# Layer with masked self-attention, latent cross-attention and a 32-expert feed-forward

A Trainium2 kernel in raw Bass, and a series of changes to it. Each change is traced through the code, then its result is given.

The kernel handles 2048 tokens as four blocks of 512: `over_blocks` peels the first and last block around a hardware loop, and `over_groups` then runs the eight expert groups two at a time, in 24 steps per pass. The tensor engine multiplies into the eight banks of `ps`, and `split_matmuls` uses a high and a low part of each operand to keep precision. ACT copies out high parts and applies the table functions, the vector engine forms low parts, norms, softmax and routing, the Pool engine takes other subtractions, and the sync engine issues the loads and stores. Order between the engines comes from explicit semaphores with counts per block, tile or step. `Own` counts the vector engine's own steps, so that `need()` waits for all of them before a dependent instruction.

## The inputs

The reference program's inputs, by name, type and shape:

~~~text
x: float32 [32, 64, 256]
ctx_512: float32 [32, 64, 64]
L0_attn_Wq: float32 [256, 256]
L0_attn_Wk: float32 [256, 256]
L0_attn_Wv: float32 [256, 256]
L0_attn_Wg: float32 [256, 256]
L0_attn_Wp: float32 [256, 256]
L0_xattn_Wq: float32 [2048, 256]
L0_xattn_w_kc_q: float32 [16, 128, 192]
L0_xattn_w_kc_kv: float32 [16, 128, 64]
L0_xattn_W_qr: float32 [16, 192, 64]
L0_xattn_W_kr: float32 [16, 64, 64]
L0_xattn_Wo: float32 [256, 2048]
L0_ffn_gate_weight: float32 [32, 256]
L0_ffn_gate_up_proj: float32 [32, 192, 256]
L0_ffn_down_proj: float32 [32, 256, 96]
L0_ffn_layer_alpha: float32 []
~~~

## The kernel

This version passes the check below. Parts that the changes do not touch are left out, as marked.

~~~python
from contextlib import ExitStack
import numpy as np
import concourse.bass as bass
from concourse import mybir
F32 = mybir.dt.float32
F32R = mybir.dt.float32r
I32 = mybir.dt.int32
ALU = mybir.AluOpType
ACT = mybir.ActivationFunctionType
AX = mybir.AxisListType.X
P = 128
D = 256
KC = D // P
SEQ = 64
TOKENS = 32 * SEQ
TILES = 4
BT = TILES * P
BLOCKS = TOKENS // BT
SEQS = BT // SEQ
PAIRS = 8
DC = 64
DQ = 192
HALF = DQ // 2
EXPERTS = 32
INTER = 96
TOPK = 8
TAU = 0.05
GROUP = 4
ROWS = GROUP * INTER // P
SHARE = INTER // ROWS
GROUPS = EXPERTS // GROUP
GW = GROUP * INTER
LN_EPS = 1e-5
RMS_EPS = float(np.finfo(np.float32).eps)
RSQRT_SEED = 1597463007.0
def build(nc, a, out, c_dram):
    ctx = ExitStack()
    sb = lambda stack, name, shape, dt=F32: stack.enter_context(nc.sbuf_tensor(name, shape, dt))
    sem = lambda name: ctx.enter_context(nc.semaphore(name))
# ... lines 40 to 70 left out
    alpha = sb(att, "alpha", [P, 1])
    small = sb(att, "small", [P, 160])
    stats = sb(att, "stats", [P, TILES, 6])
    rt = sb(att, "rt", [P, 4, TILES, EXPERTS])
    top = sb(att, "top", [P, TILES, TOPK])
    rs = sb(att, "rs", [P, 8, TILES])
    ss = small[:, 0:4]
    nt = small[:, 12:24].rearrange("p (k t) -> p k t", t=4)
    mv = small[:, 4:12].rearrange("p (t c) -> p t c", c=2)
    mx = small[:, 24:56].rearrange("p (k h) -> p k h", h=16)
    sm = small[:, 56:88].rearrange("p (k h) -> p k h", h=16)
    neg = small[:, 88:89]
    qT, kT, gT = qkgv[:, 0:2], qkgv[:, 2:4], qkgv[:, 4:6]
    v = qkgv[:, 6:8].rearrange("p a (t d) -> p (a t) d", d=D)
    e = prod[:, 0:4, :].rearrange("p (k a) n -> p k (a n)", k=2)
    flat = roped[:, :, :, :].rearrange("p a b n -> p (a b n)")
    at = flat[:, 0:2048].rearrange("p (k r s) -> p k r s", k=2, s=P)
    ct = flat[:, 2048:3072].rearrange("p (r s) -> p r s", s=P)
    raw_wq = lq[:, :, :].rearrange("p r n -> p (r n)").rearrange("p (h c) -> p h c", h=16)
    raw_kcq = flat.rearrange("p (h q) -> p h q", h=16)
    x2f = x2T_all[:, :, :].rearrange("p c n -> p (c n)")
    l_qr = x2f[:, 0:3072].rearrange("p (r t n) -> p r t n", r=PAIRS, t=3)
    r_kr = x2f[:, 3072:4096].rearrange("p (r n) -> p r n", r=PAIRS)
    raw_wo = x2f.rearrange("p (h n) -> p h n", h=16)
    raw_kv = prod[:, 0:2, :].rearrange("p a n -> p (a n)").rearrange("p (h d) -> p h d", h=16)
    raw_w = [prod[:, i, :].rearrange("p (c n) -> p c n", n=D) for i in range(2, 6)]
    att.close()
    ffn = ExitStack()
# ... lines 99 to 118 left out
    GU = KC * 2 * GW
    def gate_up(w, kc, gu, j):
        o = (kc * 2 + gu) * GW + j * P
        return w[:, o:o + P]
    def down(w, j, m):
        o = GU + j * D + m * P
        return w[:, o:o + P]
    ps = ctx.enter_context(nc.psum_tensor("ps", [P, 8, 512], F32))
    bank = lambda i: ps[:, i, :]
    LOGITS = ps[:, 7, KC * P:KC * P + TILES * EXPERTS]
    LAST_LOGITS = ps[:, 4, 0:TILES * EXPERTS]
    s_ident, s_tables = sem("ident_loaded"), sem("tables_loaded")
    s_const, s_raw0, s_raw1, s_raw2, s_raw3 = map(sem, ("const_loaded", "raw_w_loaded", "raw_a_loaded", "raw_m_loaded", "raw_u_loaded"))
    s_whi, s_wlo = sem("w_hi_ready"), sem("w_lo_ready")
    s_zero = sem("zeros_ready")
    s_aps, s_ahi, s_alo = sem("a_in_psum"), sem("a_hi_ready"), sem("a_lo_ready")
    s_mps, s_m = sem("m_in_psum"), sem("m_ready")
    s_ups, s_u = sem("u_in_psum"), sem("u_ready")
    s_xb, s_xbfree = sem("x_loaded"), sem("x_buffer_free")
    s_kv, s_kvfree = sem("kv_loaded"), sem("kv_buffer_free")
    s_ss = sem("square_sums_ready")
    s_xn = sem("xn_ready")
# ... lines 141 to 164 left out
    s_fload = [sem("even_expert_weights_loaded"), sem("odd_expert_weights_loaded")]
    s_fhi, s_flo = sem("expert_weights_hi"), sem("expert_weights_lo")
    s_ctp, s_cT, s_cdram = sem("cT_in_psum"), sem("cT_ready"), sem("cT_stored")
    s_cb = [[sem(f"routing_rows_{w}_{n}_loaded") for n in range(BLOCKS)] for w in range(2)]
    s_yhi, s_ylo = sem("y_hi_ready"), sem("y_lo_ready")
    s_g, s_up = sem("gate_in_psum"), sem("up_in_psum")
    s_sg, s_su, s_hc = sem("silu_ready"), sem("silu_up_ready"), sem("hidden_ready")
    s_hhi, s_hlo = sem("hidden_hi_ready"), sem("hidden_lo_ready")
    s_d, s_acc = sem("down_step_done"), sem("accumulated")
    s_ft, s_scale, s_res, s_out = sem("ffn_out_in_psum"), sem("final_scale_ready"), sem("result_ready"), sem("result_stored")
    class Own:
        def __init__(self, eng, s):
            self.eng, self.s, self.n = eng, s, 0
        def step(self, ins):
            ins.then_inc(self.s, 1)
            self.n += 1
            return self.n
        def need(self, n=None):
            self.eng.wait_ge(self.s, self.n if n is None else n)
        def restart(self):
            self.need()
            self.eng.sem_clear(self.s)
            self.n = 0
    def split_matmuls(pe, dst, l_hi, l_lo, r_hi, r_lo, first, last, check=False):
        pe.matmul(dst, l_hi, r_hi, start=first, stop=False, skip_group_check=check)
        pe.matmul(dst, l_hi, r_lo, start=False, stop=False, skip_group_check=check)
        return pe.matmul(dst, l_lo, r_hi, start=False, stop=last, skip_group_check=check)
    def rsqrt(dve, own, value, y, t):
        own.need()
        own.step(dve.tensor_scalar(y.bitcast(I32), value.bitcast(I32), -0.5, RSQRT_SEED, ALU.mult, ALU.add))
        for _ in range(4):
            own.need()
            own.step(dve.tensor_tensor(t, y, y, ALU.mult))
            own.need()
            own.step(dve.scalar_tensor_tensor(out=t, in0=t, scalar=-0.5, in1=value, op0=ALU.mult, op1=ALU.mult))
            own.need()
            own.step(dve.scalar_tensor_tensor(out=y, in0=t, scalar=1.5, in1=y, op0=ALU.add, op1=ALU.mult))
    STEPS = 2 * BLOCKS * ROWS
    NB = 2 * BLOCKS
    def place(k):
        return k // (BLOCKS * ROWS) % 2, k // ROWS % BLOCKS, k % ROWS
    cols = lambda n: slice(n * BT, (n + 1) * BT)
    def over_groups(eng, body):
        body(0, True, False)
        with eng.Fori(0, GROUPS // 2 - 2) as i:
            body(i + 1, False, False)
        body(GROUPS // 2 - 1, False, True)
    C_BANKS = (6, 7, 5, 4)
# ... lines 213 to 221 left out
    def cT_out(act, n):
        act.wait_ge(s_q, 24 * BLOCKS)
        act.wait_ge(s_ctp, n + 1)
        act.activation(cT[0:EXPERTS, cols(n)], ps[0:EXPERTS, C_BANKS[n], :], ACT.Copy).then_inc(s_cT, 1)
    def y_hi_out(act, n):
        src = x2T[:] if n == LAST else x2T_all[:, :, cols(n)]
        if n == LAST:
            act.wait_ge(s_x2T, 4 * BLOCKS)
        else:
            act.wait_ge(s_q, 24 * BLOCKS)
            act.wait_ge(s_kept, 32 * LAST + 1)
        act.activation(y_hi[:, :, cols(n)], src, ACT.Copy).then_inc(s_yhi, 1)
    def y_lo_out(pool, n):
        src = x2T[:] if n == LAST else x2T_all[:, :, cols(n)]
        pool.wait_ge(s_yhi, n + 1)
        pool.tensor_tensor(y_lo[:, :, cols(n)], src, y_hi[:, :, cols(n)].bitcast(F32), ALU.subtract).then_inc(s_ylo, 1)
    def f_hi_out(act, w, part):
        s = slice(part * 768, (part + 1) * 768)
        act.activation(f_hi[:, w, s], f_raw[:, w, s], ACT.Copy).then_inc(s_fhi, 1)
    def f_lo_out(pool, w, g):
        pool.wait_ge(s_fhi, g * 3 + 3)
        pool.tensor_tensor(f_lo[:, w], f_raw[:, w], f_hi[:, w].bitcast(F32), ALU.subtract).then_inc(s_flo, 1)
    def h_lo_out(eng, done, k, used=True):
        eng.wait_ge(s_hhi, done + 1)
        if used:
            eng.wait_ge(s_d, done - 2)
        if eng is nc.gpsimd and k == POOL_STEP:
            eng.wait_ge(s_hlo, done)
        eng.tensor_tensor(h_lo[:, k % 3], hc[:, k % 2], h_hi[:, k % 3].bitcast(F32), ALU.subtract).then_inc(s_hlo, 1)
    TURN_C = 7
    X2_STEP, LOGITS_STEP, ROUTE_STEPS = 0, 1, (2, 4, 5)
    FINAL_BANKS = (4, 4, 0, 2)
    POOL_STEP = 17
    FINAL_STEP = 19
    def ffn_scalar(act, x2T_out):
        def body(it, first, last):
            base = it * STEPS
            def hi(k):
                act.wait_ge(s_hc, base + k + 1)
                if not first or k >= 3:
                    act.wait_ge(s_d, base + k - 2)
                act.activation(h_hi[:, k % 3], hc[:, k % 2], ACT.Copy).then_inc(s_hhi, 1)
            for k in range(STEPS):
                act.wait_ge(s_g, base + k + 1)
                if not first or k >= 2:
                    act.wait_ge(s_su, base + k - 1)
                act.activation(sg[:, k % 2], bank(2 * (k % 2)), ACT.Silu).then_inc(s_sg, 1)
                if not first or k >= 1:
                    hi(k - 1)
                if first and k == X2_STEP:
                    x2T_out(LAST, 2, 7)
                    x2T_out(LAST, 3, 5)
                if first and k == LOGITS_STEP:
                    act.wait_ge(s_lsub, BLOCKS)
                    act.activation(rt[:, 1], rt[:, 0], ACT.Exp).then_inc(s_lexp, 1)
                if first and k == 3:
                    y_hi_out(act, LAST)
                if first and k == TURN_C:
                    cT_out(act, LAST)
                if 4 <= k < 7:
                    if k == 4:
                        act.wait_ge(s_fload[1], it * 32 + 32)
                    f_hi_out(act, 1, k - 4)
                if 14 <= k < 17 and not last:
                    if k == 14:
                        act.wait_ge(s_fload[0], it * 32 + 64)
                        act.wait_ge(s_d, base + STEPS // 2)
                    f_hi_out(act, 0, k - 14)
                if last and k == FINAL_STEP + 3:
                    final_apply(0)
            if last:
                hi(STEPS - 1)
                final_apply(1)
                final_apply(2)
                final_apply(3)
        def final_apply(n):
            f = FINAL_BANKS[n]
            y = ps[:, f:f + 2, :].rearrange("p k (t d) -> p (k t) d", d=D)
            act.wait_ge(s_scale, n + 1)
            for t in range(TILES):
                act.activation(res[:, n, t], y[:, t], ACT.Identity, bias=fscale[:, n, 1, t:t + 1],
                               scale=fscale[:, n, 0, t:t + 1]).then_inc(s_res, 1)
        over_groups(act, body)
    def ffn_pool(pool):
        y_lo_out(pool, LAST)
        def body(it, first, last):
            f_lo_out(pool, 1, 2 * it + 1)
            if not last:
                f_lo_out(pool, 0, 2 * it + 2)
            else:
                for k in range(POOL_STEP, STEPS):
                    h_lo_out(pool, it * STEPS + k, k)
        over_groups(pool, body)
    def ffn_sync(sp, keep_x2):
        def load(w, g):
            sp.dma_start(f_raw[:, w, 0:GU], a["L0_ffn_gate_up_proj"][g]).then_inc(s_fload[w], 16)
            sp.dma_start(f_raw[:, w, GU:], a["L0_ffn_down_proj"][g]).then_inc(s_fload[w], 16)
        def load_c(w, g, n):
            rows = c_dram[g, :, cols(n)].unsqueeze(1).broadcast_to((GROUP, SHARE, BT))
            sp.dma_start(cb[:, w, cols(n)], rows).then_inc(s_cb[w][n], 16)
# ... lines 322 to 336 left out
        with sp.Fori(0, GROUPS // 2 - 1) as it:
            for w in range(2):
                sp.wait_ge(s_flo, 2 * it + w + 1)
                load(w, 2 * it + w + 2)
            for w in range(2):
                for n in range(BLOCKS):
                    sp.wait_ge(s_hc, it * STEPS + w * (STEPS // 2) + ROWS * (n + 1))
                    load_c(w, 2 * it + w + 2, n)
        for n in range(BLOCKS):
            sp.wait_ge(s_res, TILES * (n + 1))
            sp.dma_start(out[n], res[:, n]).then_inc(s_out, 16)
        sp.wait_ge(s_out, 16 * BLOCKS)
    def ffn_vector(dve, own, shift_logits, route):
        dve.sem_inc(s_acc, 1)
        def final_norm(n, part):
            f = FINAL_BANKS[n]
            y = ps[:, f:f + 2, :].rearrange("p k (t d) -> p (k t) d", d=D)
            own.need()
            if part == 0:
                dve.wait_ge(s_ft, n + 1)
                for t in range(TILES):
                    own.step(dve.bn_stats(fst[:, t, :], y[:, t]))
            else:
                for t in range(TILES):
                    own.step(dve.bn_aggr(fmv[:, t, :], fst[:, t, :]))
                own.need()
                own.step(dve.tensor_scalar(fnt[:, 0], fmv[:, :, 1], LN_EPS, None, ALU.add))
                rsqrt(dve, own, fnt[:, 0], fscale[:, n, 0], fnt[:, 2])
                own.need()
                dve.scalar_tensor_tensor(out=fscale[:, n, 1], in0=fmv[:, :, 0], scalar=-1.0, in1=fscale[:, n, 0],
                                         op0=ALU.mult, op1=ALU.mult).then_inc(s_scale, 1)
                dve.wait_ge(s_scale, n + 1)
        def body(it, first, last):
            base = it * STEPS
            def lo(k):
                h_lo_out(dve, base + k, k, not first or k >= 3)
            def accumulate(nb):
                n = nb % BLOCKS
                if first and nb == LAST:
                    dve.wait_ge(s_kept, 32 * LAST + 17)
                dve.wait_ge(s_d, base + ROWS * (nb + 1))
                dve.wait_ge(s_acc, it * NB + nb + 1)
                dve.tensor_tensor(acc[:, :, cols(n)], acc[:, :, cols(n)], ps[:, 6:8, :], ALU.add).then_inc(s_acc, 1)
            for k in range(STEPS):
                if (k - 5) % ROWS == 0 and (not first or k >= 5):
                    accumulate((k - 5) // ROWS)
                w, n, j = place(k)
                dve.wait_ge(s_sg, base + k + 1)
                dve.wait_ge(s_up, base + k + 1)
                dve.tensor_tensor(su[:, k % 2], sg[:, k % 2], bank(2 * (k % 2) + 1), ALU.mult).then_inc(s_su, 1)
                if j == 0:
                    dve.wait_ge(s_cb[w][n], it * 16 + 16)
                if last and k >= POOL_STEP + 2:
                    dve.wait_ge(s_hlo, base + k - 1)
                dve.wait_ge(s_su, base + k + 1)
                dve.tensor_tensor(hc[:, k % 2], su[:, k % 2], cb[:, w, cols(n)], ALU.mult).then_inc(s_hc, 1)
                if (not first or k >= 1) and not (last and k > POOL_STEP):
                    lo(k - 1)
                if first and k == LOGITS_STEP:
                    shift_logits(LAST, LAST_LOGITS)
                if first and k in ROUTE_STEPS:
                    route(LAST, ROUTE_STEPS.index(k))
                if last and k in (FINAL_STEP + 1, FINAL_STEP + 2):
                    final_norm(0, k - FINAL_STEP - 1)
                if last and k == FINAL_STEP + 4:
                    final_norm(1, 0)
            if last:
                final_norm(1, 1)
                final_norm(2, 0)
                final_norm(2, 1)
                accumulate(NB - 1)
                final_norm(3, 0)
                final_norm(3, 1)
        over_groups(dve, body)
    def ffn_tensor(pe, turn_x2, logits):
        def body(it, first, last):
            base = it * STEPS
            def up(k):
                w, n, j = place(k)
                f = 2 * (k % 2)
                if k % (STEPS // 2) == 0:
                    pe.wait_ge(s_fhi, 3 * (2 * it + w) + 3)
                    pe.wait_ge(s_flo, 2 * it + w + 1)
# ... lines 420 to 432 left out
            def dn(k):
# ... lines 434 to 438 left out
                if j == 0:
                    pe.wait_ge(s_acc, it * NB + k // ROWS + 1)
                for m in range(KC):
                    mm = split_matmuls(pe, bank(6 + m), down(f_hi[:, w], j, m), down(f_lo[:, w], j, m),
                                       h_hi[:, k % 3], h_lo[:, k % 3], j == 0, j == ROWS - 1)
                mm.then_inc(s_d, 1)
            def turn_out(n):
                pe.wait_ge(s_acc, GROUPS * BLOCKS - BLOCKS + n + 2)
                if n == 1:
                    pe.wait_ge(s_res, TILES)
                if n >= 2:
                    pe.wait_ge(s_su, GROUPS * BLOCKS * ROWS + n - LAST)
# ... lines 451 to 481 left out
    LAST = BLOCKS - 1
    def over_blocks(eng, linear, pairs, cross):
        linear(0)
        pairs(0, False, True)
        with eng.Fori(0, LAST - 1) as b:
            cross(b, True)
            pairs(b + 1, True, True)
        cross(LAST - 1, True)
        pairs(LAST, True, False)
        cross(LAST, False)
    @block.sync
    def _(sp):
        def load_x(b):
            sp.dma_start(xb[:], a["x"][b]).then_inc(s_xb, 16)
        def load_kv(b):
            for h in range(2):
                sp.dma_start(kv[64 * h:64 * h + 64, :, :], a["ctx_512"][b]).then_inc(s_kv, 16)
        load_x(0)
        sp.dma_start(ident[:], a["ident"]).then_inc(s_ident, 16)
        for i, name in enumerate(("L0_attn_Wq", "L0_attn_Wk", "L0_attn_Wv", "L0_attn_Wg")):
            sp.dma_start(raw_w[i], a[name]).then_inc(s_raw0, 16)
        qr, kr = a["L0_xattn_W_qr"], a["L0_xattn_W_kr"]
        sp.wait_ge(s_zero, 1)
        for dst, src in (
            (l_qr[0:64, :, 0, 0:96], qr[:, :, 0, 0:96]), (l_qr[0:64, :, 1, 0:96], qr[:, :, 0, 96:192]),
            (l_qr[64:128, :, 0, 96:128], qr[:, :, 1, 0:32]), (l_qr[64:128, :, 1, 96:128], qr[:, :, 1, 96:128]),
            (l_qr[64:128, :, 2, 0:64], qr[:, :, 1, 32:96]), (l_qr[64:128, :, 2, 64:128], qr[:, :, 1, 128:192]),
            (r_kr[0:64, :, 0:64], kr[:, :, 0, :]), (r_kr[64:128, :, 64:128], kr[:, :, 1, :]),
        ):
            sp.dma_start(dst, src).then_inc(s_raw2, 16)
        for dst, name in ((mask[:], "mask"), (ropek[:], "ropek"), (wp[:], "L0_attn_Wp")):
            sp.dma_start(dst, a[name]).then_inc(s_const, 16)
        load_kv(0)
        sp.dma_start(raw_kcq, a["L0_xattn_w_kc_q"]).then_inc(s_raw1, 16)
        sp.dma_start(raw_wq, a["L0_xattn_Wq"]).then_inc(s_raw1, 16)
        sp.wait_ge(s_wlo, 4)
        sp.dma_start(raw_kv, a["L0_xattn_w_kc_kv"]).then_inc(s_raw3, 16)
        for dst, name in ((ropeq[:], "ropeq"), (rev_index[:], "rev_index"), (gate_w[:], "L0_ffn_gate_weight")):
            sp.dma_start(dst, a[name]).then_inc(s_tables, 16)
        sp.dma_start(alpha[:], a["L0_ffn_layer_alpha"].broadcast_to((P, 1))).then_inc(s_tables, 16)
        sp.wait_ge(s_mps, PAIRS)
        sp.dma_start(raw_wo, a["L0_xattn_Wo"]).then_inc(s_raw3, 16)
        def keep_x2(b):
            sp.wait_ge(s_x2T, 4 * b + 4)
            sp.dma_start(x2T_all[:, :, bass.ts(b, BT)], x2T[:]).then_inc(s_kept, 16)
        def keep_c(b):
            sp.wait_ge(s_c, b + 1)
            sp.dma_start(c_all[:, bass.ts(b, TILES), :], rt[:, 3, :, :]).then_inc(s_kept, 16)
        def next_kv(b):
            sp.wait_ge(s_bd, 2 * b + 2)
            load_kv(b + 1)
        def next_x(b):
            sp.wait_ge(s_r1, 2 * b + 2)
            load_x(b + 1)
# ... lines 536 to 546 left out
    def _(pool):
        pool.memset(x2f, 0.0).then_inc(s_zero, 1)
        pool.memset(bd[:, :, :], 0.0).then_inc(s_zero, 1)
        pool.wait_ge(s_const, 3 * 16)
        pool.wait_ge(s_zero, 2)
        cosk = ropek[:, 0, :].unsqueeze(1).broadcast_to((P, SEQS, DC))
        def rope_kv(b):
            pool.wait_ge(s_kv, 32 * b + 32)
            for lo, src in ((0, 32), (32, 0)):
                sink = ropek[:, 1, lo:lo + 32].unsqueeze(1).broadcast_to((P, SEQS, 32))
                pool.tensor_tensor(kt[:, :, lo:lo + 32], kv[:, :, src:src + 32], sink, ALU.mult).then_inc(s_kprod, 1)
            pool.wait_ge(s_kprod, 3 * b + 2)
            pool.tensor_tensor(kv[:], kv[:], cosk, ALU.mult).then_inc(s_kprod, 1)
        def diagonal(b):
            pool.wait_ge(s_kprod, 3 * b + 3)
            for h in range(2):
                r = slice(64 * h, 64 * h + 64)
                if h:
                    pool.wait_ge(s_bd, 2 * b + 1)
                pool.tensor_tensor(bd[r, :, 64 * h:64 * h + 64], kv[r], kt[r], ALU.add).then_inc(s_bd, 1)
            pool.wait_ge(s_bd, 2 * b + 2)
        def linear(b):
            rope_kv(b)
            diagonal(b)
        def pairs(b, later, following):
            if later:
                pool.wait_ge(s_uo, 4 * b)
# ... lines 574 to 593 left out
    def _(act):
        def squares(b):
            act.wait_ge(s_xb, 16 * b + 16)
            for t in range(TILES):
                act.activation(xn[:, t], xb[:, t], ACT.Square, accum_out=ss[:, t:t + 1]).then_inc(s_ss, 1)
        def xT_hi_out(b, m, s_in, s_done):
            act.wait_ge(s_in, 2 * b + m + 1)
            act.activation(xT_hi[:, m], bank((6, 7)[m]), ACT.Copy).then_inc(s_done, 1)
        def tanh(b, i):
            act.wait_ge(s_pj, 8 * b + i + 1)
            act.activation(qkgv[:, (0, 1, 2, 3, 6, 7, 4, 5)[i]], bank(6 + i % 2), ACT.Tanh, scale=0.5).then_inc(s_th, 1)
# ... lines 605 to 610 left out
        def bdT_out(b, i):
            act.wait_ge(s_bdt, 2 * b + i + 1)
            act.activation(bdT[:, 4 * i:4 * i + 4, :].rearrange("p s n -> p (s n)"), bank(6 + i), ACT.Copy)\
                .then_inc(s_bdT, 1)
        def a_hi_out(k):
            p, kc = k // KC, k % KC
            act.wait_ge(s_aps, k + 1)
            act.activation(a_hi[:, kc, p, :], ps[:, k % 4, 0:384], ACT.Copy).then_inc(s_ahi, 1)
        def linear(b):
            squares(b)
            act.wait_ge(s_raw0, 64)
            for i in range(4):
                act.activation(w_hi[:, i], raw_w[i], ACT.Copy).then_inc(s_whi, 1)
            xT_hi_out(b, 0, s_xt, s_xthi)
            xT_hi_out(b, 1, s_xt, s_xthi)
            tanh(b, 0)
            tanh(b, 1)
            for p in range(PAIRS):
                act.wait_ge(s_mps, p + 1)
                act.activation(m_w[:, p, :], ps[:, 4 + p % 2, 0:384], ACT.Copy).then_inc(s_m, 1)
            for i in range(2, 8):
                tanh(b, i)
            for k in range(12):
                a_hi_out(k)
            for p in range(PAIRS):
                act.wait_ge(s_ups, p + 1)
                act.activation(u_w[:, p, :], ps[:, 4 + p % 2, 0:D], ACT.Copy).then_inc(s_u, 1)
            xT_hi_out(b, 0, s_x1t, s_x1hi)
            xT_hi_out(b, 1, s_x1t, s_x1hi)
            for k in range(12, 16):
                a_hi_out(k)
            bdT_out(b, 0)
            bdT_out(b, 1)
        def pairs(b, later, following):
            act.wait_ge(s_x1, 4 * b + 4)
            if later:
# ... lines 647 to 660 left out
        def cross(b, following):
            n = b + 1
            def expo(t):
                for i in range(2):
                    w = e[:, t % 2, i * 512:(i + 1) * 512]
                    act.wait_ge(s_sub, 8 * b + 2 * t + i + 1)
                    act.activation(w, w, ACT.Exp).then_inc(s_exp, 1)
            def turned(t):
                act.wait_ge(s_tp, 4 * b + t + 1)
                act.activation(at[:, t % 2], ps[:, 2:4, :].rearrange("p k (r s) -> p (k r) s", s=P), ACT.Copy)\
                    .then_inc(s_at, 1)
            def context(t):
                for h in range(2):
                    act.wait_ge(s_av, 8 * b + 2 * t + h + 1)
                    act.activation(ct[:, :, 64 * h:64 * h + 64], bank(4 + h).rearrange("p (r s) -> p r s", s=SEQ),
                                   ACT.Copy).then_inc(s_ct, 1)
            xout = lambda t: x2T_out(b, t, 5 if following else 7)
            if following:
# ... lines 679 to 693 left out
                tanh(n, 6)
                expo(3)
                tanh(n, 7)
                turned(2)
                context(2)
                xout(0)
                turned(3)
                xout(1)
                context(3)
                xT_hi_out(n, 0, s_x1t, s_x1hi)
                xT_hi_out(n, 1, s_x1t, s_x1hi)
                bdT_out(n, 0)
                bdT_out(n, 1)
            else:
                for m in range(LAST):
                    cT_out(act, m)
                expo(0)
                expo(1)
                turned(0)
                context(0)
                y_hi_out(act, 0)
                expo(2)
                turned(1)
                context(1)
                act.wait_ge(s_fload[0], 32)
                f_hi_out(act, 0, 0)
                expo(3)
                turned(2)
                f_hi_out(act, 0, 1)
                context(2)
                xout(0)
                f_hi_out(act, 0, 2)
                turned(3)
                context(3)
                xout(1)
                y_hi_out(act, 1)
                y_hi_out(act, 2)
        over_blocks(act, linear, pairs, cross)
        ffn_scalar(act, x2T_out)
    @block.vector
    def _(dve):
        own = Own(dve, s_own_v)
        bc = lambda x, n: x.unsqueeze(2).broadcast_to((P, x.shape[1], n))
        def norm_rows(src, t0, n, s_done):
            for t in range(t0, t0 + n):
                own.step(dve.bn_stats(stats[:, t, :], src[:, t]))
            own.need()
            for t in range(t0, t0 + n):
                own.step(dve.bn_aggr(mv[:, t, :], stats[:, t, :]))
            own.need()
            val, y, w = (nt[:, k, t0:t0 + n] for k in range(3))
            own.step(dve.tensor_scalar(val, mv[:, t0:t0 + n, 1], LN_EPS, None, ALU.add))
            rsqrt(dve, own, val, y, w)
            own.need()
            for t in range(t0, t0 + n):
                dve.tensor_scalar(src[:, t], src[:, t], mv[:, t, 0:1], nt[:, 1, t:t + 1], ALU.subtract, ALU.mult)\
                    .then_inc(s_done, 1)
        def rms(b):
            dve.wait_ge(s_ss, 4 * b + 4)
            own.need()
            own.step(dve.tensor_scalar(nt[:, 0], ss, 1.0 / D, RMS_EPS, ALU.mult, ALU.add))
            rsqrt(dve, own, nt[:, 0], nt[:, 1], nt[:, 2])
            own.need()
            for t in range(TILES):
                dve.tensor_scalar(xn[:, t], xb[:, t], nt[:, 1, t:t + 1], None, ALU.mult).then_inc(s_xn, 1)
        def xT_lo_out(b, m, s_in, s_done):
            dve.wait_ge(s_in, 2 * b + m + 1)
            dve.tensor_tensor(xT_lo[:, m], bank(6 + m), xT_hi[:, m].bitcast(F32), ALU.subtract).then_inc(s_done, 1)
        def silu(b, i):
            dve.wait_ge(s_th, 8 * b + i + 1)
            dst = qkgv[:, (0, 1, 2, 3, 6, 7)[i]]
            dve.scalar_tensor_tensor(out=dst, in0=dst, scalar=1.0, in1=bank(6 + i % 2), op0=ALU.add, op1=ALU.mult)\
                .then_inc(s_pa, 1)
        def masked(b):
            dve.wait_ge(s_st, b + 1)
            dve.tensor_tensor(st[:].rearrange("p (t n) -> p t n", n=P), bank(6).rearrange("p (t n) -> p t n", n=P),
                              mask[:].unsqueeze(1).broadcast_to((P, TILES, P)), ALU.mult).then_inc(s_sm, 1)
        def gated(b, m):
            dve.wait_ge(s_ot, 2 * b + m + 1)
            dve.scalar_tensor_tensor(out=gT[:, m], in0=gT[:, m], scalar=1.0, in1=bank((7, 6)[m]),
                                     op0=ALU.add, op1=ALU.mult).then_inc(s_og, 1)
        def residual1(b, i):
            dve.wait_ge(s_y, 2 * b + i + 1)
            dve.scalar_tensor_tensor(
                out=xn[:, 2 * i:2 * i + 2], in0=bank(7 - i).rearrange("p (t n) -> p t n", n=D), scalar=1.0 / 16,
                in1=xb[:, 2 * i:2 * i + 2], op0=ALU.mult, op1=ALU.add).then_inc(s_r1, 1)
        def norm1(b):
            dve.wait_ge(s_r1, 2 * b + 2)
            own.need()
            norm_rows(xn, 0, TILES, s_x1)
        def a_lo_out(k):
            p, kc = k // KC, k % KC
            dve.wait_ge(s_ahi, k + 1)
            dve.tensor_tensor(a_lo[:, kc, p, :], ps[:, k % 4, 0:384], a_hi[:, kc, p, :].bitcast(F32), ALU.subtract)\
                .then_inc(s_alo, 1)
        def linear(b):
            rms(b)
            dve.wait_ge(s_raw0, 64)
            for i in range(4):
                dve.wait_ge(s_whi, i + 1)
                dve.tensor_tensor(w_lo[:, i], raw_w[i], w_hi[:, i].bitcast(F32), ALU.subtract).then_inc(s_wlo, 1)
            xT_lo_out(b, 0, s_xthi, s_xtlo)
            xT_lo_out(b, 1, s_xthi, s_xtlo)
            for i in range(6):
                silu(b, i)
            for k in range(4):
                a_lo_out(k)
            dve.wait_ge(s_const, 3 * 16)
            masked(b)
            for k in range(4, 8):
                a_lo_out(k)
            gated(b, 0)
            gated(b, 1)
            for k in range(8, 12):
                a_lo_out(k)
            residual1(b, 0)
            residual1(b, 1)
            norm1(b)
            xT_lo_out(b, 0, s_x1hi, s_x1lo)
            xT_lo_out(b, 1, s_x1hi, s_x1lo)
            for k in range(12, 16):
                a_lo_out(k)
            dve.wait_ge(s_tables, 4 * 16)
            own.step(dve.tensor_scalar(neg, alpha[:], 0.0, None, ALU.is_lt))
            own.restart()
        t64 = lambda ap: ap.rearrange("p (s n) -> p s n", n=SEQ)
        def times(dst, src, table, r=slice(0, P), o=slice(0, P)):
            return dve.tensor_tensor(
                t64(prod[o, dst, :]), t64(ps[r, src, :]),
                ropeq[r, table, :].unsqueeze(1).broadcast_to((r.stop - r.start, SEQS, SEQ)), ALU.mult)
        def pairs(b, later, following):
            own.need()
            for p in range(PAIRS):
# ... lines 827 to 829 left out
                for k in range(3):
                    if p >= 1:
                        dve.wait_ge(s_rope, 24 * b + 3 * p - 2 + k)
                    if k < 2:
                        dve.wait_ge(s_q, 24 * b + 3 * p + 2)
                        times(2 * k, f + k, 2 * k)
                        times(2 * k + 1, f + 1 - k, 2 * k + 1).then_inc(s_rp, 1)
                    else:
                        dve.wait_ge(s_q, 24 * b + 3 * p + 3)
                        times(4, f + 2, 4)
                        times(5, f + 2, 5, slice(64, 128), slice(0, 64))
                        times(5, f + 2, 5, slice(0, 64), slice(64, 128)).then_inc(s_rp, 1)
                if later and p == 0:
                    norm2(b - 1, 3)
                if later and p == 1:
                    shift_logits(b - 1, LOGITS)
                if later and 2 <= p < 5:
                    route(b - 1, p - 2)
            own.restart()
        heads = lambda ap: ap.rearrange("p (h l) -> p h l", l=SEQ)
        def shift(b, t):
            if t == 0:
                dve.wait_ge(s_rope, 24 * b + 24)
            if t >= 2:
                dve.wait_ge(s_tp, 4 * b + t - 1)
            for i in range(2):
                dve.wait_ge(s_sc, 8 * b + 2 * t + i + 1)
                sc = heads(bank(i))
                m = mx[:, t % 2, 8 * i:8 * i + 8]
                own.need()
                own.step(dve.tensor_reduce(m, sc, AX, ALU.max))
                own.need()
                dve.tensor_tensor(heads(e[:, t % 2, i * 512:(i + 1) * 512]), sc, bc(m, SEQ), ALU.subtract)\
                    .then_inc(s_sub, 1)
        def normalise(b, t):
            for i in range(2):
# ... lines 866 to 871 left out
                own.need()
                dve.tensor_tensor(w, w, bc(sm[:, 1, 8 * i:8 * i + 8], SEQ), ALU.mult).then_inc(s_nrm, 1)
        def residual2(b, t, f):
            dve.wait_ge(s_uo, 4 * b + t + 1)
            if t == 0:
                dve.wait_ge(s_x1c, b + 1)
            dve.tensor_tensor(x1[:, t], ps[:, f, 0:D], x1[:, t], ALU.add).then_inc(s_r2, 1)
        def norm2(b, t):
            dve.wait_ge(s_r2, 4 * b + t + 1)
            own.need()
            norm_rows(x1, t, 1, s_x2)
# ... lines 883 to 885 left out
        def tt(o, x, y, op):
            own.need()
            own.step(dve.tensor_tensor(o, x, y, op))
        def red(o, x, op):
            own.need()
            own.step(dve.tensor_reduce(o, x, AX, op))
        def shift_logits(b, place):
            lg = place.rearrange("p (t x) -> p t x", x=EXPERTS)
            dve.wait_ge(s_lg, b + 1)
            red(row(0), lg, ALU.max)
            own.need()
            dve.tensor_tensor(r0, lg, rb(0), ALU.subtract).then_inc(s_lsub, 1)
        def route(b, part):
            if part == 0:
                dve.wait_ge(s_lexp, b + 1)
# ... lines 901 to 931 left out
            else:
# ... lines 933 to 944 left out
                dve.wait_ge(s_kept, 32 * b + 1)
                dve.tensor_tensor(r3, r2, rb(2), ALU.mult).then_inc(s_c, 1)
        def cross(b, following):
            n = b + 1
# ... lines 949 to 1000 left out
    def _(pe):
        def turn_x(b, m, s_in, s_done):
            for t in range(TILES):
                pe.wait_ge(s_in, 4 * b + t + 1)
                mm = pe.transpose(ps[:, 6 + m, t * P:(t + 1) * P], xn[:, t, m * P:(m + 1) * P], ident[:])
            mm.then_inc(s_done, 1)
        def projection(b, i):
            w, m = (0, 1, 2, 3)[i // 2], i % 2
            if i == 0:
                pe.wait_ge(s_xtlo, 2 * b + 2)
            if i >= 2:
                pe.wait_ge(s_pa, 6 * b + i - 1)
            if w == 2:
                for t in (2 * m, 2 * m + 1):
                    s = slice(t * P, (t + 1) * P)
                    for kc in range(KC):
                        mm = split_matmuls(pe, ps[:, 6 + m, (t % 2) * D:(t % 2 + 1) * D], xT_hi[:, kc, s],
                                           xT_lo[:, kc, s], w_hi[:, w, kc, :], w_lo[:, w, kc, :],
                                           kc == 0, kc == KC - 1)
            else:
                s = slice(m * P, (m + 1) * P)
                for kc in range(KC):
                    mm = split_matmuls(pe, bank(6 + m), w_hi[:, w, kc, s], w_lo[:, w, kc, s], xT_hi[:, kc, :],
                                       xT_lo[:, kc, :], kc == 0, kc == KC - 1)
            mm.then_inc(s_pj, 1)
# ... lines 1026 to 1054 left out
        def fold_m():
            pe.wait_ge(s_raw2, 8 * 16)
            for p in range(PAIRS):
                if p >= 2:
                    pe.wait_ge(s_m, p - 1)
                for t in range(3):
                    mm = pe.matmul(ps[:, 4 + p % 2, t * P:(t + 1) * P], l_qr[:, p, t, :], r_kr[:, p, :],
                                   start=True, stop=True)
                mm.then_inc(s_mps, 1)
        def fold_a(k0, k1):
            pe.wait_ge(s_raw1, 32)
            for k in range(k0, k1):
                p, kc = k // KC, k % KC
                if k >= 4:
                    pe.wait_ge(s_alo, k - 3)
                o = ps[:, k % 4, 0:384]
                l = [raw_wq[:, 2 * p + h, kc * P:(kc + 1) * P] for h in range(2)]
                w0 = raw_kcq[:, 2 * p, :].rearrange("p (g q) -> p g q", g=2)
                w1 = raw_kcq[:, 2 * p + 1, :].rearrange("p (g q) -> p g q", g=2)
                ab = o[:, 0:256].rearrange("p (g q) -> p g q", g=2)
                pe.matmul(ab[:, :, 0:96], l[0], w0, start=True, stop=True)
                pe.matmul(ab[:, :, 96:128], l[1], w1[:, :, 0:32], start=True, stop=True)
                pe.matmul(o[:, 256:384].rearrange("p (g q) -> p g q", g=2), l[1], w1[:, :, 32:96],
                          start=True, stop=True).then_inc(s_aps, 1)
        def fold_u():
            pe.wait_ge(s_raw3, 32)
            pe.wait_ge(s_m, PAIRS)
            for p in range(PAIRS):
# ... lines 1083 to 1095 left out
            for t in range(TILES):
                for kc in range(KC):
                    mm = pe.matmul(place[:, t * EXPERTS:(t + 1) * EXPERTS], x2T[:, kc, t * P:(t + 1) * P],
                                   gate_w[:, kc, :], start=kc == 0, stop=kc == KC - 1)
            mm.then_inc(s_lg, 1)
        def linear(b):
            pe.wait_ge(s_ident, 16)
            turn_x(b, 0, s_xn, s_xt)
            turn_x(b, 1, s_xn, s_xt)
            pe.wait_ge(s_wlo, 4)
            projection(b, 0)
            projection(b, 1)
            fold_m()
            for i in range(2, 8):
                projection(b, i)
            fold_a(0, 4)
            self_scores(b)
            fold_a(4, 8)
            self_context(b, 0)
            self_context(b, 1)
            fold_a(8, 12)
            pe.wait_ge(s_const, 3 * 16)
            attn_out(b, 0)
            attn_out(b, 1)
            fold_u()
            turn_x(b, 0, s_x1, s_x1t)
            turn_x(b, 1, s_x1, s_x1t)
            fold_a(12, 16)
            turn_kv(b, 0)
            turn_kv(b, 1)
            pe.wait_ge(s_u, PAIRS)
            pe.wait_ge(s_alo, PAIRS * KC)
            pe.wait_ge(s_tables, 4 * 16)
            pe.sem_inc(s_kept, 1)
        def pairs(b, later, following):
            def latent_q(p):
                if p == 0:
# ... lines 1133 to 1166 left out
        def cross(b, following):
            n = b + 1
            def scores(t):
                pe.wait_ge(s_rp, 24 * b + 24)
                for p in range(PAIRS):
# ... lines 1172 to 1179 left out
                    if p % 4 == 3:
                        mm.then_inc(s_sc, 1)
            def turn(t):
                for p in range(PAIRS):
# ... lines 1184 to 1188 left out
            def context(t):
                pe.wait_ge(s_at, 4 * b + t + 1)
                if following and t >= 1:
                    pe.wait_ge(s_r2, 4 * b + t)
                if not following and t == 0:
                    pe.wait_ge(s_cT, LAST)
                for h in range(2):
                    if following and t == 3 and h == 1:
                        pe.wait_ge(s_x2T, 4 * b + 2)
                    if not following and t >= 1:
                        pe.wait_ge(s_ct, 8 * b + 2 * t)
                    pe.matmul(bank(4 + h), bd[:, 2 * t + h, :], at[:, t % 2, :, 64 * h:64 * h + 64],
                              start=True, stop=True).then_inc(s_av, 1)
            def project(t):
# ... lines 1203 to 1208 left out
                mm.then_inc(s_uo, 1)
            def xout(t):
                if following:
                    pe.wait_ge(s_ct, 8 * b + 6)
                if t >= 1:
                    pe.wait_ge(s_x2T, 4 * b + t)
                turn_x2(b, t, 5 if following else 7)
# ... lines 1216 to 1284 left out
def _constants():
# ... lines 1286 to 1302 left out
    c["ropek"] = np.ascontiguousarray(np.tile(np.stack([cos, sin], axis=1), (2, 1, 1))).astype(f)
    c["rev_index"] = np.tile(np.arange(EXPERTS, 0, -1, dtype=f)[None], (P, 1))
    return c
def kernel(**inputs):
# ... lines 1307 to 1329 left out
    aps = {n: nc.dram_tensor("in_" + n, v.shape, mybir.dt.from_np(v.dtype), kind="ExternalInput").ap()
           for n, v in arrays.items()}
    out = nc.dram_tensor("out", (BLOCKS, P, TILES, D), F32, kind="ExternalOutput").ap()
    c_dram = nc.dram_tensor("routing", (GROUPS, GROUP, TOKENS), F32).ap()
# ... lines 1334 to 1337 left out
~~~

## The check

Each version is built for the chip and then run in the instruction-level simulator with its race detector on. The run must end, and the outputs must be finite and agree with the reference within bounds. A version can fail by a data race (a PSUM bank conflict among them), a semaphore race, a deadlock, NaN or inf, wrong values, a read of memory that it has not written, or a refusal by the build. The simulator fills memory that was never written with NaN and refuses most reads of bytes that still belong to an earlier tile.

## Change 1, to the kernel above

~~~diff
--- before.py
+++ after.py
@@ -1102,10 +1102,11 @@
             pe.wait_ge(s_ident, 16)
             turn_x(b, 0, s_xn, s_xt)
             turn_x(b, 1, s_xn, s_xt)
-            pe.wait_ge(s_wlo, 4)
+            pe.wait_ge(s_wlo, 1)
             projection(b, 0)
             projection(b, 1)
             fold_m()
+            pe.wait_ge(s_wlo, 4)
             for i in range(2, 8):
                 projection(b, i)
             fold_a(0, 4)
~~~

The tensor engine's wait on `s_wlo` before `projection(b, 0)` is lowered from 4 to 1, and the wait for 4 now stands after `fold_m()`. Two things are to be checked: whether `projection(b, 0)` and `projection(b, 1)` read only slices of `w_hi` and `w_lo` that the first `s_wlo` count covers, and whether `fold_m()` depends on nothing that the wait for 4 ordered.

`projection(b, i)` picks its weight by `w, m = (0, 1, 2, 3)[i // 2], i % 2`. For `i` of 0 and 1 `w` is 0, so of the weights the matmuls read only `w_hi[:, 0]` and `w_lo[:, 0]`. The vector engine raises `s_wlo` once per slice, from slice 0 upwards, and its queue is strict FIFO (the Trainium skill, "PSUM — Partial Sum Buffer"), so count 1 belongs to `w_lo[:, 0]`. That subtraction stood behind `dve.wait_ge(s_whi, i + 1)`, hence behind ACT's write of `w_hi[:, 0]`. Count 1 covers both. Slices 1 to 3 are read from `projection(b, 2)` on, behind the moved wait for 4.

`fold_m()` waits `s_raw2` for 8 * 16 and reads `l_qr` and `r_kr`, the views of `x2f` which those eight loads fill. It writes banks 4 and 5, while the projections write 6 and 7. From the third pair on it waits `s_m`, ACT's copies out of its banks; ACT reaches them after `tanh(b, 1)`, whose `projection(b, 1)` is already issued. ACT's `w_hi` copies precede that `tanh`, so nothing in `fold_m()` rests on the wait for 4, and that wait is met.

Verdict: it passes the check.

Result: the version passed the check.

## Change 2, on top of change 1

~~~diff
--- before.py
+++ after.py
@@ -128,7 +128,8 @@
     LOGITS = ps[:, 7, KC * P:KC * P + TILES * EXPERTS]
     LAST_LOGITS = ps[:, 4, 0:TILES * EXPERTS]
     s_ident, s_tables = sem("ident_loaded"), sem("tables_loaded")
-    s_const, s_raw0, s_raw1, s_raw2, s_raw3 = map(sem, ("const_loaded", "raw_w_loaded", "raw_a_loaded", "raw_m_loaded", "raw_u_loaded"))
+    s_raw0 = [sem(f"raw_w{c}_loaded") for c in "qkvg"]
+    s_const, s_raw1, s_raw2, s_raw3 = map(sem, ("const_loaded", "raw_a_loaded", "raw_m_loaded", "raw_u_loaded"))
     s_whi, s_wlo = sem("w_hi_ready"), sem("w_lo_ready")
     s_zero = sem("zeros_ready")
     s_aps, s_ahi, s_alo = sem("a_in_psum"), sem("a_hi_ready"), sem("a_lo_ready")
@@ -253,6 +254,9 @@
     FINAL_BANKS = (4, 4, 0, 2)
     POOL_STEP = 17
     FINAL_STEP = 19
+    def final_sum(n):
+        f = FINAL_BANKS[n]
+        return ps[:, f:f + 2, :].rearrange("p k (t d) -> p (k t) d", d=D)
     def ffn_scalar(act, x2T_out):
         def body(it, first, last):
             base = it * STEPS
@@ -295,10 +299,9 @@
                 final_apply(2)
                 final_apply(3)
         def final_apply(n):
-            f = FINAL_BANKS[n]
-            y = ps[:, f:f + 2, :].rearrange("p k (t d) -> p (k t) d", d=D)
+            y = final_sum(n)
             act.wait_ge(s_scale, n + 1)
-            for t in range(TILES):
+            for t in range(2 if n == LAST else TILES):
                 act.activation(res[:, n, t], y[:, t], ACT.Identity, bias=fscale[:, n, 1, t:t + 1],
                                scale=fscale[:, n, 0, t:t + 1]).then_inc(s_res, 1)
         over_groups(act, body)
@@ -349,8 +352,7 @@
     def ffn_vector(dve, own, shift_logits, route):
         dve.sem_inc(s_acc, 1)
         def final_norm(n, part):
-            f = FINAL_BANKS[n]
-            y = ps[:, f:f + 2, :].rearrange("p k (t d) -> p (k t) d", d=D)
+            y = final_sum(n)
             own.need()
             if part == 0:
                 dve.wait_ge(s_ft, n + 1)
@@ -403,10 +405,14 @@
             if last:
                 final_norm(1, 1)
                 final_norm(2, 0)
+                accumulate(NB - 1)
                 final_norm(2, 1)
-                accumulate(NB - 1)
                 final_norm(3, 0)
                 final_norm(3, 1)
+                y = final_sum(LAST)
+                for t in (2, 3):
+                    dve.tensor_scalar(res[:, LAST, t], y[:, t], fmv[:, t, 0:1], fscale[:, LAST, 0, t:t + 1],
+                                      ALU.subtract, ALU.mult).then_inc(s_res, 1)
         over_groups(dve, body)
     def ffn_tensor(pe, turn_x2, logits):
         def body(it, first, last):
@@ -499,7 +505,7 @@
         load_x(0)
         sp.dma_start(ident[:], a["ident"]).then_inc(s_ident, 16)
         for i, name in enumerate(("L0_attn_Wq", "L0_attn_Wk", "L0_attn_Wv", "L0_attn_Wg")):
-            sp.dma_start(raw_w[i], a[name]).then_inc(s_raw0, 16)
+            sp.dma_start(raw_w[i], a[name]).then_inc(s_raw0[i], 16)
         qr, kr = a["L0_xattn_W_qr"], a["L0_xattn_W_kr"]
         sp.wait_ge(s_zero, 1)
         for dst, src in (
@@ -618,11 +624,14 @@
             act.activation(a_hi[:, kc, p, :], ps[:, k % 4, 0:384], ACT.Copy).then_inc(s_ahi, 1)
         def linear(b):
             squares(b)
-            act.wait_ge(s_raw0, 64)
-            for i in range(4):
+            def w_hi_out(i):
+                act.wait_ge(s_raw0[i], 16)
                 act.activation(w_hi[:, i], raw_w[i], ACT.Copy).then_inc(s_whi, 1)
+            w_hi_out(0)
             xT_hi_out(b, 0, s_xt, s_xthi)
             xT_hi_out(b, 1, s_xt, s_xthi)
+            for i in range(1, 4):
+                w_hi_out(i)
             tanh(b, 0)
             tanh(b, 1)
             for p in range(PAIRS):
@@ -788,12 +797,14 @@
                 .then_inc(s_alo, 1)
         def linear(b):
             rms(b)
-            dve.wait_ge(s_raw0, 64)
-            for i in range(4):
+            def w_lo_out(i):
                 dve.wait_ge(s_whi, i + 1)
                 dve.tensor_tensor(w_lo[:, i], raw_w[i], w_hi[:, i].bitcast(F32), ALU.subtract).then_inc(s_wlo, 1)
+            w_lo_out(0)
             xT_lo_out(b, 0, s_xthi, s_xtlo)
             xT_lo_out(b, 1, s_xthi, s_xtlo)
+            for i in range(1, 4):
+                w_lo_out(i)
             for i in range(6):
                 silu(b, i)
             for k in range(4):
~~~

`s_raw0` becomes one semaphore per weight, the first split moves ahead of the others, `accumulate(NB - 1)` moves earlier, and the vector engine writes the last block's tiles 2 and 3. Two things are to be checked: whether each `s_res` threshold in `ffn_sync` implies that its own block of `res` is complete, and whether `w_lo_out` reads `raw_w[i]` only after its load has landed.

ACT now raises `s_res` four times in each of `final_apply(0)` to `final_apply(2)` and twice in `final_apply(3)`, where `range(2 if n == LAST else TILES)` stops after tile 1. The vector engine adds two at `res[:, LAST, t]`, for a total of 16. The sync engine waits for `TILES * (n + 1)`, that is 4, 8, 12 and 16, and each store reads all of `res[:, n]`.

The vector engine's two tiles follow `final_norm(3, 1)`. On the way there `final_norm` and `accumulate` wait for `s_ft`, `s_d`, `s_acc`, `s_scale` and `own`. The tensor engine's `pe.wait_ge(s_res, TILES)` in `turn_out` puts them after ACT's count of 4, but not after `final_apply(1)`. With ACT at 6, two counts from the vector engine make 8, and the store of `out[1]` starts with `res[:, 1, 2:4]` unwritten.

`w_lo_out(i)` waits `s_whi` for `i + 1`. ACT raises `s_whi` in slice order, each time after `act.wait_ge(s_raw0[i], 16)`, the full count of that load, so `raw_w[i]` has landed. The fault is the count on `s_res`, which two unordered engines share.

Verdict: it fails with a semaphore race.

Result: the version failed with a semaphore race.

~~~text
SemaphoreRace: DVE (I-4304) increments semaphore 200:result_ready from 12 to 13 and is not ordered after SP (I-278)'s wait for it >= 8, which can be met by Activation (I-1652) (incremented it to 5), Activation (I-1653) (incremented it to 6), Activation (I-1654) (incremented it to 7), Activation (I-1655) (incremented it to 8) and also by Activation (I-1652) (incremented it to 5), Activation (I-1653) (incremented it to 6), Activation (I-1654) (incremented it to 7) and this update: on hardware the wait may pass after either.
~~~

## Change 3, on top of change 1

~~~diff
--- before.py
+++ after.py
@@ -80,6 +80,7 @@
     mx = small[:, 24:56].rearrange("p (k h) -> p k h", h=16)
     sm = small[:, 56:88].rearrange("p (k h) -> p k h", h=16)
     neg = small[:, 88:89]
+    half = small[:, 89:90]
     qT, kT, gT = qkgv[:, 0:2], qkgv[:, 2:4], qkgv[:, 4:6]
     v = qkgv[:, 6:8].rearrange("p a (t d) -> p (a t) d", d=D)
     e = prod[:, 0:4, :].rearrange("p (k a) n -> p k (a n)", k=2)
@@ -128,7 +129,8 @@
     LOGITS = ps[:, 7, KC * P:KC * P + TILES * EXPERTS]
     LAST_LOGITS = ps[:, 4, 0:TILES * EXPERTS]
     s_ident, s_tables = sem("ident_loaded"), sem("tables_loaded")
-    s_const, s_raw0, s_raw1, s_raw2, s_raw3 = map(sem, ("const_loaded", "raw_w_loaded", "raw_a_loaded", "raw_m_loaded", "raw_u_loaded"))
+    s_raw0 = [sem(f"raw_w{c}_loaded") for c in "qkvg"]
+    s_const, s_raw1, s_raw2, s_raw3 = map(sem, ("const_loaded", "raw_a_loaded", "raw_m_loaded", "raw_u_loaded"))
     s_whi, s_wlo = sem("w_hi_ready"), sem("w_lo_ready")
     s_zero = sem("zeros_ready")
     s_aps, s_ahi, s_alo = sem("a_in_psum"), sem("a_hi_ready"), sem("a_lo_ready")
@@ -171,6 +173,7 @@
     s_sg, s_su, s_hc = sem("silu_ready"), sem("silu_up_ready"), sem("hidden_ready")
     s_hhi, s_hlo = sem("hidden_hi_ready"), sem("hidden_lo_ready")
     s_d, s_acc = sem("down_step_done"), sem("accumulated")
+    s_res_end = sem("last_tiles_ready")
     s_ft, s_scale, s_res, s_out = sem("ffn_out_in_psum"), sem("final_scale_ready"), sem("result_ready"), sem("result_stored")
     class Own:
         def __init__(self, eng, s):
@@ -189,14 +192,17 @@
         pe.matmul(dst, l_hi, r_hi, start=first, stop=False, skip_group_check=check)
         pe.matmul(dst, l_hi, r_lo, start=False, stop=False, skip_group_check=check)
         return pe.matmul(dst, l_lo, r_hi, start=False, stop=last, skip_group_check=check)
-    def rsqrt(dve, own, value, y, t):
+    def rsqrt(dve, own, value, y, t, half=None):
         own.need()
         own.step(dve.tensor_scalar(y.bitcast(I32), value.bitcast(I32), -0.5, RSQRT_SEED, ALU.mult, ALU.add))
-        for _ in range(4):
+        for _ in range(3):
             own.need()
-            own.step(dve.tensor_tensor(t, y, y, ALU.mult))
-            own.need()
-            own.step(dve.scalar_tensor_tensor(out=t, in0=t, scalar=-0.5, in1=value, op0=ALU.mult, op1=ALU.mult))
+            if half is not None:
+                own.step(dve.scalar_tensor_tensor(out=t, in0=y, scalar=half, in1=y, op0=ALU.mult, op1=ALU.mult))
+            else:
+                own.step(dve.tensor_tensor(t, y, y, ALU.mult))
+                own.need()
+                own.step(dve.scalar_tensor_tensor(out=t, in0=t, scalar=-0.5, in1=value, op0=ALU.mult, op1=ALU.mult))
             own.need()
             own.step(dve.scalar_tensor_tensor(out=y, in0=t, scalar=1.5, in1=y, op0=ALU.add, op1=ALU.mult))
     STEPS = 2 * BLOCKS * ROWS
@@ -253,6 +259,9 @@
     FINAL_BANKS = (4, 4, 0, 2)
     POOL_STEP = 17
     FINAL_STEP = 19
+    def final_sum(n):
+        f = FINAL_BANKS[n]
+        return ps[:, f:f + 2, :].rearrange("p k (t d) -> p (k t) d", d=D)
     def ffn_scalar(act, x2T_out):
         def body(it, first, last):
             base = it * STEPS
@@ -295,10 +304,9 @@
                 final_apply(2)
                 final_apply(3)
         def final_apply(n):
-            f = FINAL_BANKS[n]
-            y = ps[:, f:f + 2, :].rearrange("p k (t d) -> p (k t) d", d=D)
+            y = final_sum(n)
             act.wait_ge(s_scale, n + 1)
-            for t in range(TILES):
+            for t in range(2 if n == LAST else TILES):
                 act.activation(res[:, n, t], y[:, t], ACT.Identity, bias=fscale[:, n, 1, t:t + 1],
                                scale=fscale[:, n, 0, t:t + 1]).then_inc(s_res, 1)
         over_groups(act, body)
@@ -343,14 +351,15 @@
                     sp.wait_ge(s_hc, it * STEPS + w * (STEPS // 2) + ROWS * (n + 1))
                     load_c(w, 2 * it + w + 2, n)
         for n in range(BLOCKS):
-            sp.wait_ge(s_res, TILES * (n + 1))
+            sp.wait_ge(s_res, TILES * (n + 1) - 2 * (n == LAST))
+            if n == LAST:
+                sp.wait_ge(s_res_end, 2)
             sp.dma_start(out[n], res[:, n]).then_inc(s_out, 16)
         sp.wait_ge(s_out, 16 * BLOCKS)
     def ffn_vector(dve, own, shift_logits, route):
         dve.sem_inc(s_acc, 1)
         def final_norm(n, part):
-            f = FINAL_BANKS[n]
-            y = ps[:, f:f + 2, :].rearrange("p k (t d) -> p (k t) d", d=D)
+            y = final_sum(n)
             own.need()
             if part == 0:
                 dve.wait_ge(s_ft, n + 1)
@@ -403,10 +412,14 @@
             if last:
                 final_norm(1, 1)
                 final_norm(2, 0)
+                accumulate(NB - 1)
                 final_norm(2, 1)
-                accumulate(NB - 1)
                 final_norm(3, 0)
                 final_norm(3, 1)
+                y = final_sum(LAST)
+                for t in (2, 3):
+                    dve.tensor_scalar(res[:, LAST, t], y[:, t], fmv[:, t, 0:1], fscale[:, LAST, 0, t:t + 1],
+                                      ALU.subtract, ALU.mult).then_inc(s_res_end, 1)
         over_groups(dve, body)
     def ffn_tensor(pe, turn_x2, logits):
         def body(it, first, last):
@@ -499,7 +512,7 @@
         load_x(0)
         sp.dma_start(ident[:], a["ident"]).then_inc(s_ident, 16)
         for i, name in enumerate(("L0_attn_Wq", "L0_attn_Wk", "L0_attn_Wv", "L0_attn_Wg")):
-            sp.dma_start(raw_w[i], a[name]).then_inc(s_raw0, 16)
+            sp.dma_start(raw_w[i], a[name]).then_inc(s_raw0[i], 16)
         qr, kr = a["L0_xattn_W_qr"], a["L0_xattn_W_kr"]
         sp.wait_ge(s_zero, 1)
         for dst, src in (
@@ -618,11 +631,14 @@
             act.activation(a_hi[:, kc, p, :], ps[:, k % 4, 0:384], ACT.Copy).then_inc(s_ahi, 1)
         def linear(b):
             squares(b)
-            act.wait_ge(s_raw0, 64)
-            for i in range(4):
+            def w_hi_out(i):
+                act.wait_ge(s_raw0[i], 16)
                 act.activation(w_hi[:, i], raw_w[i], ACT.Copy).then_inc(s_whi, 1)
+            w_hi_out(0)
             xT_hi_out(b, 0, s_xt, s_xthi)
             xT_hi_out(b, 1, s_xt, s_xthi)
+            for i in range(1, 4):
+                w_hi_out(i)
             tanh(b, 0)
             tanh(b, 1)
             for p in range(PAIRS):
@@ -788,12 +804,14 @@
                 .then_inc(s_alo, 1)
         def linear(b):
             rms(b)
-            dve.wait_ge(s_raw0, 64)
-            for i in range(4):
+            def w_lo_out(i):
                 dve.wait_ge(s_whi, i + 1)
                 dve.tensor_tensor(w_lo[:, i], raw_w[i], w_hi[:, i].bitcast(F32), ALU.subtract).then_inc(s_wlo, 1)
+            w_lo_out(0)
             xT_lo_out(b, 0, s_xthi, s_xtlo)
             xT_lo_out(b, 1, s_xthi, s_xtlo)
+            for i in range(1, 4):
+                w_lo_out(i)
             for i in range(6):
                 silu(b, i)
             for k in range(4):
~~~

The weight loads get separate semaphores, `rsqrt` runs three steps and gains an optional `half`, and the vector engine writes the last block's tiles 2 and 3, counted on `s_res_end`. Two things are to be checked: whether three steps from `RSQRT_SEED` bring every normalisation within the bounds, and whether the waits on `s_res` and `s_res_end` cover every tile of `res` that each store reads.

`rsqrt` begins with the bits of `value` times -0.5 plus `RSQRT_SEED`, the well-known guess whose relative error stays under 3.5 percent; rounding these integers to fp32 adds about 1e-5. One step takes an error e to about 1.5 e², which gives values below 2e-3, 6e-6 and 6e-11 after one, two and three. An fp32 result resolves about 6e-8, so a fourth step has nothing left to correct. `rms`, `norm_rows` and `final_norm` pass no `half`, so the branch with three instructions and an `own.need()` before each one runs.

ACT alone raises `s_res`: 4 in each of `final_apply(0)` to `final_apply(2)`, then 2, so 14. The sync engine waits for 4, 8, 12 and `TILES * (n + 1) - 2 * (n == LAST)` = 14, then for 2 on `s_res_end`, which the vector engine raises after tiles 2 and 3. Every tile that a store reads is counted. Those two tiles follow `final_norm(3, 1)`, which ends on `dve.wait_ge(s_scale, n + 1)`. They lie in bank 3 while ACT's tiles 0 and 1 lie in bank 2, so the two engines' reads do not collide. `w_lo_out(i)` still follows the load of `raw_w[i]`, through `s_whi` and ACT's wait for 16 on `s_raw0[i]`. The moved `accumulate(NB - 1)` waits for `s_d` and `s_acc`; ACT's `hi(STEPS - 1)`, which feeds the last down step, stands before `final_apply(1)`, so neither count hangs on `final_norm(2, 1)`.

Verdict: it passes the check.

Result: the version passed the check.

## Change 4, on top of change 3

~~~diff
--- before.py
+++ after.py
@@ -759,7 +759,9 @@
             own.need()
             val, y, w = (nt[:, k, t0:t0 + n] for k in range(3))
             own.step(dve.tensor_scalar(val, mv[:, t0:t0 + n, 1], LN_EPS, None, ALU.add))
-            rsqrt(dve, own, val, y, w)
+            if n == 1:
+                own.step(dve.tensor_scalar(half, mv[:, t0:t0 + n, 1], LN_EPS, -0.5, ALU.add, ALU.mult))
+            rsqrt(dve, own, val, y, w, half if n == 1 else None)
             own.need()
             for t in range(t0, t0 + n):
                 dve.tensor_scalar(src[:, t], src[:, t], mv[:, t, 0:1], nt[:, 1, t:t + 1], ALU.subtract, ALU.mult)\
~~~

`norm_rows` for a single tile now computes `half` from the variance and passes it to `rsqrt`, which then takes two instructions per step. Two things are to be checked: whether `half` holds -0.5 times the value in `val`, in a column of `small` nothing else uses, and whether the `own` waits order its write before every read in `rsqrt` and those reads before its next write.

`val` is `mv[:, t0:t0 + n, 1]` plus `LN_EPS`. `half` takes the same input through `LN_EPS, -0.5, ALU.add, ALU.mult`, so it is that sum times -0.5, exact in fp32. With `n` = 1 it is one value per partition, which `scalar=half` needs; `norm1` passes `TILES` and keeps `None`. The views of `small` take columns 0 to 88, ending in `neg = small[:, 88:89]`, and `half` takes column 89. Each step then forms `t` as `y` times `half` times `y`, equal to -0.5 times `val` times `y` squared.

The write of `half` is an `own.step`, so the `own.need()` that opens `rsqrt` waits for it along with `val`. Such waits matter: with no semaphore between two consecutive vector instructions, a [P,1] result used as the second one's scalar operand is read stale (the Trainium skill, "VectorE: DVE Perf Modes"). Inside the loop one `own.need()` stands before `t` is formed and another before `y` is updated. Each read of `half` is a counted step too, and `norm_rows` calls `own.need()` after `rsqrt`, so the last read is complete before the next tile's write of `half`.

Verdict: it passes the check.

Result: the version passed the check.

## Change 5, on top of change 3

~~~diff
--- before.py
+++ after.py
@@ -759,7 +759,9 @@
             own.need()
             val, y, w = (nt[:, k, t0:t0 + n] for k in range(3))
             own.step(dve.tensor_scalar(val, mv[:, t0:t0 + n, 1], LN_EPS, None, ALU.add))
-            rsqrt(dve, own, val, y, w)
+            if n == 1:
+                own.step(dve.tensor_scalar(half, mv[:, t0:t0 + n, 1], LN_EPS, -0.5, ALU.add, ALU.mult))
+            rsqrt(dve, own, val, y, w, half if n == 1 else None)
             own.need()
             for t in range(t0, t0 + n):
                 dve.tensor_scalar(src[:, t], src[:, t], mv[:, t, 0:1], nt[:, 1, t:t + 1], ALU.subtract, ALU.mult)\
@@ -1120,11 +1122,10 @@
             pe.wait_ge(s_ident, 16)
             turn_x(b, 0, s_xn, s_xt)
             turn_x(b, 1, s_xn, s_xt)
-            pe.wait_ge(s_wlo, 1)
+            pe.wait_ge(s_wlo, 4)
             projection(b, 0)
             projection(b, 1)
             fold_m()
-            pe.wait_ge(s_wlo, 4)
             for i in range(2, 8):
                 projection(b, i)
             fold_a(0, 4)
~~~

Single-tile `norm_rows` passes `rsqrt` a precomputed `half`, and the tensor engine again waits for `s_wlo` to reach 4 before `projection(b, 0)`. Two things are to be checked: whether `half` is written before `rsqrt` reads it and stays unchanged until its last read, and whether `s_wlo` can reach 4 without ACT or the vector engine waiting on a projection that stands behind that wait.

In `norm_rows` the step that writes `half` follows the one that writes `val`, and both read `mv` after an `own.need()`. `rsqrt` then waits for the whole `own` count before its first instruction, so `half` is complete before the loop reads it through `scalar=half`. The loop writes only `t` and `y`, which are columns of `nt`, while `half` is column 89 of `small`. The three reads are counted steps, and `norm_rows` waits for them with `own.need()` before it returns to a caller that could write `half` again.

Ahead of its wait for 4 the tensor engine issues both `turn_x` calls. ACT runs `squares`, `w_hi_out(0)`, two `xT_hi_out` and `w_hi_out(1)` to `w_hi_out(3)` before `tanh(b, 0)`; these need only loads, issued before the sync engine's first wait, and `s_xt` from `turn_x`. The vector engine runs `rms`, which needs `s_ss` from `squares` and feeds `turn_x` through `s_xn`, then `w_lo_out(0)`, two `xT_lo_out` and `w_lo_out(1)` to `w_lo_out(3)`, all before `silu(b, 0)`. The first need of a projection is `s_pj` in `tanh`, after all four `w_hi` copies, so `s_wlo` reaches 4 without one.

Verdict: it passes the check.

Result: the version passed the check.
